# A change to a kernel

A Trainium2 kernel in raw Bass. Each change is traced through the code before it is run; then its result is given, and at the end why.

## The inputs

From the reference program:

~~~python
kernel_name = 'mk_recurrent_d1_jaxref_r4_81f34e'
~~~

The reference program's inputs, by name, type and shape:

~~~text
L0_attn_x: float32 [16, 512, 256]
L0_attn_conv_dw_w: float32 [256, 1, 3]
L0_attn_conv_dw_b: float32 [256]
L0_attn_conv_pw_w: float32 [256, 256]
L0_attn_conv_pw_b: float32 [256]
L0_attn_conv_norm_g: float32 [256]
L0_attn_gru_norm_g: float32 [256]
L0_attn_gru_w: float32 [512, 256]
L0_attn_ff_norm_g: float32 [256]
L0_attn_ff_w1: float32 [1024, 256]
L0_attn_ff_b1: float32 [1024]
L0_attn_ff_w2: float32 [256, 1024]
L0_attn_ff_b2: float32 [256]
L0_ffn_w_gate: float32 [704, 256]
L0_ffn_w_up: float32 [704, 256]
L0_ffn_w_down: float32 [256, 704]
~~~

## The kernel

This version passes the check below. Parts that the changes do not touch are left out, as marked.

~~~python
import concourse.bass as bass
from concourse import mybir
from contextlib import ExitStack
F32 = mybir.dt.float32
F32R = mybir.dt.float32r
BF16 = mybir.dt.bfloat16
I16 = mybir.dt.uint16
ALU = mybir.AluOpType
ACT = mybir.ActivationFunctionType
AX = mybir.AxisListType
P = 128
LN_EPS = 1e-5
NORM_FLOOR_SQ = 1e-24
FP4_BLOCK = 16
FP4_MAX = 6.0
SCALE_FLOOR = 1e-12
UNIT = 2.0 ** -63
HALF_CODE = 32
CODE_MASK = 0xFFC0
NUDGE = 1.0 + 2.0 ** -22
class Steps:
    def __init__(self, sem):
        self.sem, self.base, self.n = sem, 0, 0
    def start(self, base):
        self.base, self.n = base, 0
    def mark(self, instruction):
        self.n += 1
        instruction.then_inc(self.sem, 1)
        return self.base + self.n
def mixed_recurrent_kernel(nc, x, columns, pw_t, gru_t, w1_t, w2_t, w_gate, w_up, w_down, identity, out):
    B, L, D = x.shape
    T = L // P
    KD = D // P
    NF = w1_t.shape[1]
    KF = NF // P
    NI = w_gate.shape[0]
    HALF = NI // 2
    KI = -(-NI // P)
    LAST = NI - (KI - 1) * P
    NBD, NBI = D // FP4_BLOCK, NI // FP4_BLOCK
    NFULL = NI // P
    WT = 2 * NFULL + 1
    assert B % 2 == 0 and 2 * LAST == P and KD == 2 and T == 4
    ctx = ExitStack()
    with ctx:
        def sb(name, shape, dt=F32):
            return ctx.enter_context(nc.sbuf_tensor(name, shape, dt))
        def ps(name, shape, dt=F32):
            return ctx.enter_context(nc.psum_tensor(name, shape, dt))
        def sem(name):
            return ctx.enter_context(nc.semaphore(name))
# ... lines 52 to 82 left out
        xq_hi = sb("xq_hi", [P, KD, L], F32R)
        xq_lo = sb("xq_lo", [P, KD, L], F32R)
# ... lines 85 to 98 left out
        sl = sb("sl", [P, 2, HALF])
        hid = sb("hid", [P, T, NI])
# ... lines 101 to 116 left out
        gu_rows = hid[:].rearrange("p t n -> p (t n)")[:, 0:WT * D].rearrange("p (t d) -> p t d", d=D)
        gu_ps = ps("gu_ps", [P, 2, 2, 512])
        w_ps = ps("w_ps", [P, 4, 512])
        ld_x = sem("x_loaded")
# ... lines 121 to 154 left out
        bc_done = sem("bc_done")
        xs_ready = sem("xs_ready")
        xshi_ready = sem("xshi_ready")
        xslo_ready = sem("xslo_ready")
        gate_done = sem("gate_done")
        hidden_done = sem("hidden_done")
        coef_ready = sem("coef_ready")
# ... lines 162 to 166 left out
        gelu_ready = sem("gelu_ready")
        ff2_done = sem("ff2_done")
        sg_ready = sem("sg_ready")
        out_ready = sem("out_ready")
        last_ready = sem("last_ready")
        stored = sem("stored")
        gu_done = sem("gu_done")
        silu_ready = sem("silu_ready")
        hid_ready = sem("hid_ready")
        hq_ready = sem("hq_ready")
        hqt_done = sem("hqt_done")
        hqthi_ready = sem("hqthi_ready")
        hqtlo_ready = sem("hqtlo_ready")
        dn_done = sem("dn_done")
        g_ready = sem("g_ready")
        dve_step = sem("dve_step")
        pool_step = sem("pool_step")
        x_v = x.rearrange("b (t p) d -> b p t d", p=P)
        out_v = out.rearrange("b (t p) d -> b p t d", p=P)
        block = ctx.enter_context(nc.Block())
        scaled_weights = ((ld_gru, gru_f, gru_hi, gru_lo), (ld_w1, w1_f, w1_hi, w1_lo))
        def ff1_bank(j):
            return gu_ps[:, 1 - j // 2 % 2, j % 2, :]
        hqt_ps = (w_ps[:, 2:4, :].rearrange("p b n -> p (b n)")[:, 0:KI * P]
                  .rearrange("p (k n) -> p k n", n=P))
        def weight_places(p, dst):
            bank = w_ps[:, 2 + p % 2, :].rearrange("p (k t n) -> p k t n", k=KD, t=2)
            places = []
            for t in range(min(2, WT - 2 * p)):
                r = 2 * p + t
                if r < 2 * NFULL:
                    at = r // NFULL * NI + r % NFULL * P
                    places.append((dst[:, :, at:at + P], bank[:, :, t, :]))
                else:
                    for u in range(2):
                        at = u * NI + NFULL * P
                        places.append((dst[:, :, at:at + LAST], bank[:, :, t, u * LAST:(u + 1) * LAST]))
            return places
        def over_chunks(engine, body):
            body(0, 0, False, True)
            with engine.Fori(0, (B - 2) // 2) as i:
                body(i * 2 + 1, 1, True, True)
                body(i * 2 + 2, 0, True, True)
            return body(B - 1, 1, True, False)
        @block.sync
        def _(sp):
# ... lines 213 to 222 left out
            def load(c):
                sp.wait_ge(xn_ready, c)
                sp.dma_start(x_in[:], x_v[c]).then_inc(ld_x, 16)
            def store(c):
                sp.wait_ge(out_ready, c + 1)
                sp.dma_start(out_v[c], o[:]).then_inc(stored, 16)
# ... lines 229 to 240 left out
        def _(pool):
# ... lines 242 to 246 left out
            def layernorm_scales(c, base):
                steps.start(base)
                pool.wait_ge(stats_ready, c + 1)
                TT = nc.gpsimd.tensor_tensor
                TT(rstd[:], ln_in[:], neg_half[:], ALU.pow).then_inc(rstd_ready, 1)
                pool.wait_ge(rstd_ready, c + 1)
                n = steps.mark(TT(rms_t[:, 1, :], rms_t[:, 0, :], rstd[:], ALU.mult))
                pool.wait_ge(pool_step, n)
                n = steps.mark(TT(rms_t[:, 2, :], rms_t[:, 1, :], rstd[:], ALU.mult))
                pool.wait_ge(pool_step, n)
                TT(rms0[:], rms_t[:, 2, :], neg_half[:], ALU.pow).then_inc(rms0_ready, 1)
            def rms_scale(n):
                pool.wait_ge(ss_ready, n + 1)
                nc.gpsimd.tensor_tensor(inv_rms[:], ss_row[:], neg_half[:], ALU.pow).then_inc(inv_ready, 1)
            def output_sum(c, parity):
                pool.wait_ge(sg_ready, T * (c + 1))
                pool.wait_ge(xres_ready, 16 * (c + 1))
                nc.gpsimd.tensor_tensor(o[:], o[:], x_res[:, parity], ALU.add).then_inc(out_ready, 1)
            layernorm_scales(0, 1)
            for j, (_, src, hi, lo) in enumerate(scaled_weights):
                for k in range(KD):
                    pool.wait_ge(whi_ready, KD * j + k + 1)
                    nc.gpsimd.tensor_tensor(lo[:, k, :], src[:, k, :], hi[:, k, :].bitcast(F32),
                                            ALU.subtract).then_inc(wlo_ready, 1)
            def body(c, parity, tail, front):
                rms_scale(c * 2)
                if front:
                    layernorm_scales(c + 1, 1 + (c + 1) * 2)
                rms_scale(c * 2 + 1)
                if tail:
                    output_sum(c - 1, 1 - parity)
            over_chunks(pool, body)
        @block.vector
        def _(dve):
            V = nc.vector
            steps = Steps(dve_step)
            def blocks(ap, nb):
                return ap.rearrange("p (b k) -> p b k", k=FP4_BLOCK)
            def spread(ap, nb):
                return ap.unsqueeze(2).to_broadcast([P, nb, FP4_BLOCK])
            def fp4_scales(src, nb):
                am, scale, wide, inv = q_amax[:, 0:nb], q_scale[:, 0:nb], q_wide[:, 0:nb], q_inv[:, 0:nb]
                s = steps.mark(V.tensor_reduce(am, blocks(src, nb), AX.X, ALU.max, apply_absolute_value=True))
                dve.wait_ge(dve_step, s)
                s = steps.mark(V.tensor_scalar(wide, am, NUDGE / FP4_MAX / UNIT, SCALE_FLOOR * NUDGE / UNIT,
                                               ALU.mult, ALU.max))
                V.tensor_scalar(scale, am, 1.0 / FP4_MAX / UNIT, SCALE_FLOOR / UNIT, ALU.mult, ALU.max)
                dve.wait_ge(dve_step, s)
                return steps.mark(V.reciprocal(inv, wide))
            def fp4_ratios(src, nb, scales):
                dve.wait_ge(dve_step, scales)
                return steps.mark(V.scalar_tensor_tensor(blocks(q_y[:, 0:nb * FP4_BLOCK], nb), blocks(src, nb),
                                                         UNIT, spread(q_inv[:, 0:nb], nb), ALU.mult, ALU.mult))
            def fp4_round(nb, ratios):
                n = nb * FP4_BLOCK
                high_half = q_y[:, 0:n].bitcast(I16).rearrange("p (n h) -> p n h", h=2)[:, :, 1]
                dve.wait_ge(dve_step, ratios)
                s = steps.mark(V.tensor_scalar(q_e[:, 0:n], high_half, HALF_CODE, None, ALU.add))
                dve.wait_ge(dve_step, s)
                return steps.mark(V.tensor_scalar(q_m[:, 0:n], q_e[:, 0:n], CODE_MASK, None, ALU.bitwise_and))
            def fp4_values(dst, nb, rounded):
                dve.wait_ge(dve_step, rounded)
                return V.scalar_tensor_tensor(blocks(dst, nb), blocks(q_m[:, 0:nb * FP4_BLOCK].bitcast(BF16), nb),
                                              1.0 / UNIT, spread(q_scale[:, 0:nb], nb), ALU.mult, ALU.mult)
            def quantise(src, dst, nb):
                rounded = fp4_round(nb, fp4_ratios(src, nb, fp4_scales(src, nb)))
                return fp4_values(dst, nb, rounded)
            def front_moments(c):
                dve.wait_ge(ld_x, 16 * (c + 1))
                for t in range(T):
                    last = V.bn_stats(stats[:, t, :], x_in[:, t, :])
                s = steps.mark(last)
                dve.wait_ge(dve_step, s)
                V.memset(carrier[:], 0.0)
                for t in range(T):
                    last = V.bn_aggr(moments[:, t, :], stats[:, t, :])
                s = steps.mark(last)
                dve.wait_ge(dve_step, s)
                var = moments[:, :, 1]
                V.tensor_scalar(ln_in[:], var, 1.0, LN_EPS, ALU.mult, ALU.add)
                V.tensor_scalar(rms_t[:, 0, :], var, 1.0, NORM_FLOOR_SQ * LN_EPS / D, ALU.mult,
                                ALU.max).then_inc(stats_ready, 1)
            def front_rows(c):
                dve.wait_ge(rstd_ready, c + 1)
                dve.wait_ge(pw_done, KD * c)
                dve.wait_ge(xc_ready, c)
                for t in range(T):
                    last = V.tensor_scalar(xn[:, t, :], x_in[:, t, :], moments[:, t, 0:1],
                                           rstd[:, t:t + 1], ALU.subtract, ALU.mult)
                last.then_inc(xn_ready, 1)
                dve.wait_ge(xn_ready, c + 1)
            def front_fp4(c):
                dve.wait_ge(xqt_done, KD * c)
                flat = lambda a: a[:].rearrange("p t d -> p (t d)")
                quantise(flat(xn), flat(xq), T * NBD).then_inc(xq_ready, 1)
            def front_taps(c):
                for k in range(KD):
                    dve.wait_ge(y0_ready, KD * c + k + 1)
                    tap = lambda j: w_ps[:, k, 0:L - (2 - j)]
                    s = steps.mark(V.scalar_tensor_tensor(y[:, k, 1:L], tap(1), dww[:, k, 1:2], y[:, k, 1:L],
                                                          ALU.mult, ALU.add))
                    dve.wait_ge(dve_step, s)
                    V.scalar_tensor_tensor(y[:, k, 2:L], tap(0), dww[:, k, 0:1], y[:, k, 2:L],
                                           ALU.mult, ALU.add).then_inc(y_ready, 1)
            def front_fp4_low(c):
                for k in range(KD):
                    dve.wait_ge(xqhi_ready, KD * c + k + 1)
                    V.tensor_tensor(xq_lo[:, k, :], gu_ps[:, 1, k, :], xq_hi[:, k, :].bitcast(F32),
                                    ALU.subtract).then_inc(xqlo_ready, 1)
            def hidden(c, t, h):
                dve.wait_ge(silu_ready, 2 * T * c + 2 * t + h + 1)
                V.tensor_tensor(hid[:, t, h * HALF:(h + 1) * HALF], sl[:, h, :],
                                gu_ps[:, h, 1, 0:HALF], ALU.mult).then_inc(hid_ready, 1)
            def hidden_scales(c, t):
                dve.wait_ge(hid_ready, 2 * T * c + 2 * t + 2)
                return fp4_scales(hid[:, t, :], NBI)
            def hidden_values(c, t, rounded):
                dve.wait_ge(hqt_done, KD + T * c + t - 1)
                fp4_values(hq[:, t % 2, 0:NI], NBI, rounded).then_inc(hq_ready, 1)
            def hidden_low(c, t):
                dve.wait_ge(hqthi_ready, T * c + t + 1)
                dve.wait_ge(dn_done, T * c + t)
                V.tensor_tensor(hqt_lo[:], hqt_ps, hqt_hi[:].bitcast(F32), ALU.subtract).then_inc(hqtlo_ready, 1)
            def add_squares(n):
                dve.wait_ge(sq_ready, KD * (n + 1))
                V.tensor_tensor(sqs[:], sq[:, 0, :], sq[:, 1, :], ALU.add).then_inc(sqs_ready, 1)
            def clamp_sums(n, bank):
                dve.wait_ge(ss_done, n + 1)
                V.tensor_scalar(ss_row[:], bank[:, 0:T], 1.0 / D, NORM_FLOOR_SQ / D, ALU.mult,
                                ALU.max).then_inc(ss_ready, 1)
            def scaled(n, src, bank, ready):
                dve.wait_ge(bc_done, n + 1)
                dve.wait_ge(*ready)
                for k in range(KD):
                    V.tensor_tensor(xs[:, k, :], bank, src[:, k, :], ALU.mult).then_inc(xs_ready, 1)
            def scaled_low(n):
                for k in range(KD):
                    dve.wait_ge(xshi_ready, KD * n + k + 1)
                    V.tensor_tensor(xs_lo[:, k, :], xs[:, k, :], xs_hi[:, k, :].bitcast(F32),
                                    ALU.subtract).then_inc(xslo_ready, 1)
            def recurrence(c, k):
                dve.wait_ge(sigh_ready, KD * c + k + 1)
                V.scalar_tensor_tensor(cand[:, k, :], gu_ps[:, k, 1, :], 0.5, cand[:, k, :],
                                       ALU.add, ALU.max).then_inc(cand_ready, 1)
                dve.wait_ge(cand_ready, KD * c + k + 1)
                s = steps.mark(V.tensor_tensor(cand[:, k, :], cand[:, k, :], take[:, k, :], ALU.mult))
                dve.wait_ge(dve_step, s)
                s = steps.mark(V.tensor_tensor_scan(x2[:, k, :], keep[:, k, :], cand[:, k, :], 0.0,
                                                    ALU.mult, ALU.add))
                dve.wait_ge(dve_step, s)
                V.tensor_tensor(x2[:, k, :], x2[:, k, :], x1[:, k, :], ALU.add).then_inc(x2_ready, 1)
            def weight_low(p):
                dve.wait_ge(wqhi_ready, p + 1)
                for (lo, src), (hi, _) in zip(weight_places(p, gu_lo), weight_places(p, gu_hi)):
                    last = V.tensor_tensor(lo, src, hi.bitcast(F32), ALU.subtract)
                last.then_inc(wqlo_ready, 1)
            def output(c, t, bank):
                dve.wait_ge(ff2_done, T * c + t + 1)
                if t == 0:
                    dve.wait_ge(stored, 16 * c + 16)
                V.tensor_tensor(o[:, t, :], bank[:, 0:D], g[:, t, :], ALU.mult).then_inc(sg_ready, 1)
            V.memset(carrier[:], 0.0).then_inc(stored, 16)
            dve.wait_ge(ld_const, 32)
            s = steps.mark(V.tensor_scalar(gains[:], gains[:], 1.0, None, ALU.add))
            dve.wait_ge(dve_step, s)
            for k in range(KD):
                last = V.tensor_scalar(dww[:, k, :], dww[:, k, :], gains[:, 0, k:k + 1], None, ALU.mult)
            last.then_inc(small_ready, 1)
            dve.wait_ge(small_ready, 1)
# ... lines 416 to 432 left out
            def down_weight(e):
                dve.wait_ge(wqt_done, NFULL + e)
                quantise(dn_rows[:, e, :], hq[:, e, 0:NI], NBI).then_inc(wq_ready, 1)
            def down_weight_low(e):
                dve.wait_ge(dnhi_ready, e + 1)
                cut = slice(e * P, (e + 1) * P)
                V.tensor_tensor(dn_lo[:, :, cut], hqt_ps, dn_hi[:, :, cut].bitcast(F32),
                                ALU.subtract).then_inc(dnlo_ready, 1)
            prologue_steps = steps.n
            quant = 6
            chunk_steps = 4 * quant + 2 * KD + (2 + quant) + KD
            first_steps = chunk_steps - 2
            def body(c, parity, tail, front):
                steps.start(prologue_steps + first_steps + (c - 1) * chunk_steps if tail else prologue_steps)
                if tail:
                    hidden_values(c - 1, 1, fp4_round(NBI, steps.base))
                hidden(c, 0, 0)
                hidden(c, 0, 1)
                if tail:
                    scales = hidden_scales(c - 1, 2)
                hidden(c, 1, 0)
                add_squares(c * 2)
                if tail:
                    hidden_low(c - 1, 1)
                hidden(c, 1, 1)
                if tail:
                    ratios = fp4_ratios(hid[:, 2, :], NBI, scales)
                else:
                    down_weight(0)
                clamp_sums(c * 2, w_ps[:, 0, :])
                if tail:
                    rounded = fp4_round(NBI, ratios)
                hidden(c, 2, 0)
                if tail:
                    hidden_values(c - 1, 2, rounded)
                    scales = hidden_scales(c - 1, 3)
                hidden(c, 2, 1)
                if tail:
                    ratios = fp4_ratios(hid[:, 3, :], NBI, scales)
                    hidden_low(c - 1, 2)
                else:
                    down_weight_low(0)
                    down_weight(1)
                scaled(c * 2, x1, w_ps[:, 1, :], (x1_ready, KD * (c + 1)))
                if tail:
                    dve.wait_ge(dve_step, ratios)
                hidden(c, 3, 0)
                scaled_low(c * 2)
                if tail:
                    rounded = fp4_round(NBI, ratios)
                hidden(c, 3, 1)
                if tail:
                    hidden_values(c - 1, 3, rounded)
                else:
                    down_weight_low(1)
                if front:
                    front_moments(c + 1)
                recurrence(c, 0)
                if tail:
                    hidden_low(c - 1, 3)
                recurrence(c, 1)
                add_squares(c * 2 + 1)
                if tail:
                    output(c - 1, 0, w_ps[:, 0, :])
                clamp_sums(c * 2 + 1, gu_ps[:, 0, 0, :])
                if front:
                    front_rows(c + 1)
                scales = hidden_scales(c, 0)
                scaled(c * 2 + 1, x2, gu_ps[:, 0, 1, :], (x2_ready, KD * (c + 1)))
                scaled_low(c * 2 + 1)
                if tail:
                    output(c - 1, 1, w_ps[:, 1, :])
                ratios = fp4_ratios(hid[:, 0, :], NBI, scales)
                hidden_values(c, 0, fp4_round(NBI, ratios))
                if tail:
                    output(c - 1, 2, w_ps[:, 2, :])
                    output(c - 1, 3, w_ps[:, 3, :])
                if front:
                    front_fp4(c + 1)
                    front_taps(c + 1)
                ratios = fp4_ratios(hid[:, 1, :], NBI, hidden_scales(c, 1))
                hidden_low(c, 0)
                if front:
                    front_fp4_low(c + 1)
                    assert steps.n == (chunk_steps if tail else first_steps), steps.n
                return ratios
            ratios = over_chunks(dve, body)
            for t in range(1, T):
                if t > 1:
                    ratios = fp4_ratios(hid[:, t, :], NBI, hidden_scales(B - 1, t))
                hidden_values(B - 1, t, fp4_round(NBI, ratios))
                hidden_low(B - 1, t)
            for t in range(T):
                dve.wait_ge(g_ready, T * (B - 1) + t + 1)
                output(B - 1, t, gu_ps[:, t // 2, t % 2, :])
                dve.wait_ge(sg_ready, T * (B - 1) + t + 1)
                if t == 0:
# ... lines 530 to 532 left out
        def _(act):
            A = nc.scalar
# ... lines 535 to 537 left out
            act.dma_start(gru_f, gru_t.rearrange("(t p) n -> p t n", p=P)).then_inc(ld_gru, 16)
            def front_xc(c):
                act.wait_ge(xn_ready, c + 1)
                act.wait_ge(rms0_ready, c + 1)
                act.wait_ge(xct_done, KD * c)
                for t in range(T):
                    last = A.activation(xc[:, t, :], xn[:, t, :], ACT.Copy, scale=rms0[:, t:t + 1])
                last.then_inc(xc_ready, 1)
            def front_y(c):
                for k in range(KD):
                    act.wait_ge(xct_done, KD * c + k + 1)
                    act.wait_ge(pw_done, KD * c)
                    A.activation(y[:, k, :], w_ps[:, k, :], ACT.Identity, bias=biases[:, 0, k:k + 1],
                                 scale=dww[:, k, 2:3]).then_inc(y0_ready, 1)
            def front_xq(c):
                for k in range(KD):
                    act.wait_ge(xqt_done, KD * c + k + 1)
                    act.wait_ge(gu_done, 2 * T * c)
                    A.copy(xq_hi[:, k, :], gu_ps[:, 1, k, :]).then_inc(xqhi_ready, 1)
            def conv_residual(c):
                for k in range(KD):
                    act.wait_ge(pw_done, KD * c + k + 1)
                    act.wait_ge(x2_ready, KD * c)
                    A.activation(x1[:, k, :], w_ps[:, k, :], ACT.Identity,
                                 bias=biases[:, 1, k:k + 1]).then_inc(x1_ready, 1)
            def residual_squares(c):
                for k in range(KD):
                    act.wait_ge(pw_done, KD * c + k + 1)
                    act.wait_ge(sqs_ready, 2 * c)
                    act.wait_ge(xslo_ready, 2 * KD * c)
                    A.activation(sq[:, k, :], w_ps[:, k, :], ACT.Square,
                                 bias=biases[:, 1, k:k + 1]).then_inc(sq_ready, 1)
            def squares(n, ready, c, src):
                for k in range(KD):
                    act.wait_ge(ready, KD * c + k + 1)
                    act.wait_ge(sqs_ready, n)
                    act.wait_ge(xslo_ready, KD * n)
                    A.activation(sq[:, k, :], src[:, k, :], ACT.Square).then_inc(sq_ready, 1)
            def silu_gate(c, t, halves=(0, 1)):
                for h in halves:
                    n = 2 * T * c + 2 * t + h
                    act.wait_ge(gu_done, n + 1)
                    if not (isinstance(c, int) and n < 2):
                        act.wait_ge(hid_ready, n - 1)
                    A.activation(sl[:, h, :], gu_ps[:, h, 0, 0:HALF], ACT.Silu).then_inc(silu_ready, 1)
            def high_part(n, readers):
                for k in range(KD):
                    act.wait_ge(xs_ready, KD * n + k + 1)
                    act.wait_ge(*readers)
                    A.copy(xs_hi[:, k, :], xs[:, k, :]).then_inc(xshi_ready, 1)
            def hq_columns(c, t):
                act.wait_ge(hqt_done, KD + T * c + t + 1)
                act.wait_ge(dn_done, T * c + t)
                A.copy(hqt_hi[:], hqt_ps).then_inc(hqthi_ready, 1)
            def silu_f(c, t, bank=w_ps[:, 2, :]):
                act.wait_ge(dn_done, T * c + t + 1)
                if t == 0:
                    act.wait_ge(sg_ready, T * c)
                A.activation(g[:, t, :], bank[:, 0:D], ACT.Silu).then_inc(g_ready, 1)
            def gate(c, k):
                act.wait_ge(gate_done, KD * c + k + 1)
                act.wait_ge(x2_ready, KD * c)
                A.activation(keep[:, k, :], gu_ps[:, k, 0, :], ACT.Sigmoid, scale=-1.0)
                A.activation(take[:, k, :], gu_ps[:, k, 0, :], ACT.Sigmoid).then_inc(coef_ready, 1)
                act.wait_ge(hidden_done, KD * c + k + 1)
                A.activation(cand[:, k, :], gu_ps[:, k, 1, :], ACT.Sigmoid).then_inc(sigh_ready, 1)
            def biased_residual(c):
                for k in range(KD):
                    act.wait_ge(ff2_done, T * c)
                    A.activation(x2b[:, k, :], x2[:, k, :], ACT.Identity,
                                 bias=biases[:, 2, k:k + 1]).then_inc(x2b_ready, 1)
            def gelus(c, tiles):
                act.wait_ge(ff2_done, T * c)
                for j in tiles:
                    act.wait_ge(ff1_done, KF * c + j + 1)
                    A.activation(act1[:, j, :], ff1_bank(j), ACT.Gelu,
                                 bias=b1c[:, j:j + 1]).then_inc(gelu_ready, 1)
            def keep_x(c, parity):
                if not (isinstance(c, int) and c < 2):
                    act.wait_ge(out_ready, c - 1)
                act.wait_ge(xres_ready, 16 * c)
                act.dma_start(x_res[:, parity], x_v[c]).then_inc(xres_ready, 16)
            act.wait_ge(ld_const, 32)
            act.wait_ge(small_ready, 1)
            keep_x(0, 0)
            front_xc(0)
            front_y(0)
            for j, (load, src, _, _) in enumerate(scaled_weights):
# ... lines 626 to 639 left out
            def down_columns(e):
                act.wait_ge(hqt_done, e + 1)
                A.copy(dn_hi[:, :, e * P:(e + 1) * P], hqt_ps).then_inc(dnhi_ready, 1)
            def body(c, parity, tail, front):
                conv_residual(c)
                silu_gate(c, 0)
                if tail:
                    hq_columns(c - 1, 1)
                residual_squares(c)
                silu_gate(c, 1)
                if tail:
                    silu_f(c - 1, 1)
                silu_gate(c, 2)
                if tail:
                    hq_columns(c - 1, 2)
                else:
                    down_columns(0)
                high_part(c * 2, (ff1_done, KF * c))
                silu_gate(c, 3, (0,))
                if tail:
                    silu_f(c - 1, 2)
                else:
                    down_columns(1)
                silu_gate(c, 3, (1,))
                gate(c, 0)
                gate(c, 1)
                if tail:
                    hq_columns(c - 1, 3)
                squares(c * 2 + 1, x2_ready, c, x2)
                if tail:
                    silu_f(c - 1, 3)
                if front:
                    front_xc(c + 1)
                high_part(c * 2 + 1, (hidden_done, KD * (c + 1)))
                biased_residual(c)
                gelus(c, range(KF // 2))
                if front:
                    front_y(c + 1)
                gelus(c, range(KF // 2, KF))
                hq_columns(c, 0)
                if front:
                    front_xq(c + 1)
                silu_f(c, 0, w_ps[:, 2 if front else 0, :])
                if front:
                    keep_x(c + 1, 1 - parity)
            over_chunks(act, body)
# ... lines 686 to 689 left out
        def _(pe):
            M = nc.tensor
            def product(psum, left, right, first, last):
                if isinstance(left, tuple):
                    terms = ((left[0], right[0]), (left[0], right[1]), (left[1], right[0]))
                else:
                    terms = ((left, right),)
                for i, (l, r) in enumerate(terms):
                    done = M.matmul(psum, l, r, start=first and i == 0, stop=last and i == len(terms) - 1)
                return done
            def front_transposes(c, src, ready, k, bank, done):
                pe.wait_ge(ready, c + 1)
                for t in range(T):
                    last = M.transpose(bank[:, t * P:(t + 1) * P], src[:, t, k * P:(k + 1) * P], ident[:])
                last.then_inc(done, 1)
            def front_xc(c):
                for k in range(KD):
                    front_transposes(c, xc, xc_ready, k, w_ps[:, k, :], xct_done)
            def pointwise(c):
                for e in range(KD):
                    pe.wait_ge(y_ready, KD * (c + 1))
                    for t in range(T):
                        M.matmul(w_ps[:, e, t * P:(t + 1) * P], xn[:, t, e * P:(e + 1) * P], ident[:],
                                 is_transpose=True, start=t == 0, stop=False)
                    for k in range(KD):
                        last = product(w_ps[:, e, :], pw[:, k, e * P:(e + 1) * P], y[:, k, :], False, k == KD - 1)
                    last.then_inc(pw_done, 1)
            def gate_up(c, t, h):
                n = 2 * T * c + 2 * t + h
                if t == 0:
                    pe.wait_ge(xqhi_ready, KD * (c + 1))
                    pe.wait_ge(xqlo_ready, KD * (c + 1))
                    pe.wait_ge(gelu_ready, KF * c)
                else:
                    pe.wait_ge(hid_ready, n - 1)
                tok = slice(t * P, (t + 1) * P)
                for u in range(2):
                    cut = slice(u * NI + h * HALF, u * NI + (h + 1) * HALF)
                    for k in range(KD):
                        last = product(gu_ps[:, h, u, 0:HALF], (xq_hi[:, k, tok], xq_lo[:, k, tok]),
                                       (gu_hi[:, k, cut], gu_lo[:, k, cut]), k == 0, k == KD - 1)
                last.then_inc(gu_done, 1)
            def sum_squares(n, bank, free):
                pe.wait_ge(sqs_ready, n + 1)
                pe.wait_ge(*free)
                for t in range(T):
                    last = M.matmul(bank[:, t:t + 1], sqs[:, t * P:(t + 1) * P], ones[:, 0:1],
                                    start=True, stop=True)
                last.then_inc(ss_done, 1)
            def spread_scale(n, bank, free):
                pe.wait_ge(inv_ready, n + 1)
                pe.wait_ge(*free)
                for t in range(T):
                    last = M.transpose(bank[:, t * P:(t + 1) * P], inv_rms[:, t:t + 1].to_broadcast([P, P]),
                                       ident[:])
                last.then_inc(bc_done, 1)
            def hq_transposes(c, t, free):
                pe.wait_ge(hq_ready, T * c + t + 1)
                pe.wait_ge(*free)
                for k in range(KI):
                    last = M.transpose(w_ps[:, 2 + k // 4, k % 4 * P:(k % 4 + 1) * P],
                                       hq[:, t % 2, k * P:(k + 1) * P], ident[:])
                last.then_inc(hqt_done, 1)
            def down(c, t, bank=w_ps[:, 2, :]):
                pe.wait_ge(hqthi_ready, T * c + t + 1)
                pe.wait_ge(hqtlo_ready, T * c + t + 1)
                for k in range(KI):
                    last = product(bank[:, 0:D], (hqt_hi[:, k, :], hqt_lo[:, k, :]),
                                   (dn_hi[:, k, :], dn_lo[:, k, :]), k == 0, k == KI - 1)
                last.then_inc(dn_done, 1)
            def gru(c, k):
                pe.wait_ge(xshi_ready, KD * (2 * c + 1))
                pe.wait_ge(xslo_ready, KD * (2 * c + 1))
                pe.wait_ge(hid_ready, 2 * T * (c + 1) - 1 + k)
                for which, done in ((1, gate_done), (0, hidden_done)):
                    at = which * D + k * P
                    for q in range(KD):
                        last = product(gu_ps[:, k, 1 - which, :],
                                       (gru_hi[:, q, at:at + P], gru_lo[:, q, at:at + P]),
                                       (xs_hi[:, q, :], xs_lo[:, q, :]), q == 0, q == KD - 1)
                    last.then_inc(done, 1)
            def ff1(c, tiles):
                pe.wait_ge(xshi_ready, KD * (2 * c + 2))
                pe.wait_ge(xslo_ready, KD * (2 * c + 2))
                for j in tiles:
                    if j >= 4:
                        pe.wait_ge(gelu_ready, KF * c + j - 3)
                    for q in range(KD):
                        last = product(ff1_bank(j),
                                       (w1_hi[:, q, j * P:(j + 1) * P], w1_lo[:, q, j * P:(j + 1) * P]),
                                       (xs_hi[:, q, :], xs_lo[:, q, :]), q == 0, q == KD - 1)
                    last.then_inc(ff1_done, 1)
            def ff2(c, t, bank, free):
                pe.wait_ge(gelu_ready, KF * (c + 1))
                pe.wait_ge(x2b_ready, KD * (c + 1))
                if free:
                    pe.wait_ge(*free)
                tok = slice(t * P, (t + 1) * P)
                for k in range(KD):
                    M.matmul(bank[:, k * P:(k + 1) * P], x2b[:, k, tok], ident[:], is_transpose=True,
                             start=k == 0, stop=False)
                for j in range(KF):
                    last = product(bank[:, 0:D], act1[:, j, tok], w2[:, j, :], False, j == KF - 1)
                last.then_inc(ff2_done, 1)
            pe.wait_ge(ld_const, 32)
            front_xc(0)
            for k in range(KD):
                front_transposes(0, xq, xq_ready, k, gu_ps[:, 1, k, :], xqt_done)
            pe.wait_ge(ld_pw, 16)
            pointwise(0)
            for p in range(NFULL + 1):
                tiles = min(2, WT - 2 * p)
# ... lines 802 to 815 left out
            def down_weight(e):
                pe.wait_ge(wq_ready, NFULL + 2 + e)
                pe.wait_ge(dnlo_ready, e)
                for k in range(KI):
                    last = M.transpose(w_ps[:, 2 + k // 4, k % 4 * P:(k % 4 + 1) * P],
                                       hq[:, e, k * P:(k + 1) * P], ident[:])
                last.then_inc(hqt_done, 1)
            def body(c, parity, tail, front):
                gate_up(c, 0, 0)
                gate_up(c, 0, 1)
                if tail:
                    hq_transposes(c - 1, 1, (g_ready, T * c - 3))
                gate_up(c, 1, 0)
                gate_up(c, 1, 1)
                sum_squares(c * 2, w_ps[:, 0, :], (x1_ready, KD * (c + 1)))
                if tail:
                    down(c - 1, 1)
                gate_up(c, 2, 0)
                gate_up(c, 2, 1)
                spread_scale(c * 2, w_ps[:, 1, :], (x1_ready, KD * (c + 1)))
                if tail:
                    hq_transposes(c - 1, 2, (g_ready, T * c - 2))
                else:
                    down_weight(0)
                gate_up(c, 3, 0)
                if tail:
                    down(c - 1, 2)
                gate_up(c, 3, 1)
                if not tail:
                    down_weight(1)
                gru(c, 0)
                gru(c, 1)
                if tail:
                    hq_transposes(c - 1, 3, (g_ready, T * c - 1))
                    ff2(c - 1, 0, w_ps[:, 0, :], (ss_ready, 2 * c + 1))
                    down(c - 1, 3)
                sum_squares(c * 2 + 1, gu_ps[:, 0, 0, :], (coef_ready, KD * c + 1))
                if tail:
                    ff2(c - 1, 1, w_ps[:, 1, :], (xs_ready, KD * (2 * c + 1)))
                spread_scale(c * 2 + 1, gu_ps[:, 0, 1, :], (cand_ready, KD * c + 1))
                if tail:
                    ff2(c - 1, 2, w_ps[:, 2, :], (g_ready, T * c))
                    ff2(c - 1, 3, w_ps[:, 3, :], (hqtlo_ready, T * c))
                ff1(c, range(KF // 2))
                if not tail:
                    pe.wait_ge(dnlo_ready, KD)
                if front:
                    if tail:
                        pe.wait_ge(sg_ready, T * c - 2)
                    front_xc(c + 1)
                ff1(c, range(KF // 2, KF))
                hq_transposes(c, 0, (sg_ready, T * c))
                if front:
                    pe.wait_ge(gelu_ready, KF * c + KF - 2)
                    for k in range(KD):
                        front_transposes(c + 1, xq, xq_ready, k, gu_ps[:, 1, k, :], xqt_done)
                else:
                    ff2(c, 0, gu_ps[:, 0, 0, :], None)
                if front:
                    pointwise(c + 1)
                down(c, 0, w_ps[:, 2 if front else 0, :])
            over_chunks(pe, body)
            for t in range(1, T):
                hq_transposes(B - 1, t, (hqtlo_ready, T * (B - 1) + t))
                ff2(B - 1, t, gu_ps[:, t // 2, t % 2, :], None)
                if t >= 2:
                    pe.wait_ge(g_ready, T * (B - 1) + t - 1)
                down(B - 1, t, w_ps[:, t % 2, :])
def kernel(**inputs):
    import numpy as np
    import concourse.bacc as bacc
# ... lines 887 to 890 left out
    B, L, D = x.shape
    KD = D // P
    def as_columns(v):
        return v.reshape(-1, P).T
    taps = a["attn_conv_dw_w"][:, 0, :].reshape(KD, P, 3).transpose(1, 0, 2).reshape(P, KD * 3)
    columns = np.concatenate([taps] + [as_columns(a[n]) for n in (
# ... lines 897 to 912 left out
    args = [nc.dram_tensor(n, v.shape, mb.dt.from_np(v.dtype), kind="ExternalInput").ap()
            for n, v in arrays.items()]
    out = nc.dram_tensor("out_dram", x.shape, mb.dt.float32, kind="ExternalOutput").ap()
    mixed_recurrent_kernel(nc, *args, out)
    result = run_bass_kernel_spmd(nc, [arrays], core_ids=[0])
    return result.results[0]["out_dram"]
~~~

## The check

Each version is built for the chip and then run in the instruction-level simulator with its race detector on. The run must end, and the outputs must be finite and agree with the reference within bounds. A version can fail by a data race, a semaphore race, a deadlock, NaN or inf, wrong values, a read of memory that it has not written, or a refusal by the build. The simulator fills memory that was never written with NaN and refuses most reads of bytes that still belong to an earlier tile. The race detector takes semaphore waits and drains, with what follows from them, as order. Queue order serves between TensorE's matmuls and transposes, except in the row-tile case below; on another engine it does not order a compute instruction's write after an earlier compute instruction's read, whatever the distance. It also counts as data races, when nothing orders them, two engines on one PSUM bank and 32-partition quadrant, reads included; two matmuls from different row tiles of one tiling mode into one bank and quadrant; and two Pool instructions in which different Q7 cores both read or both write the same 16 partitions, the cores being counted from each operand's start partition. A wait on an engine's compute instruction covers its earlier compute instructions. Most reads of SBUF or PSUM bytes last written under another tensor's name are refused, padding included.

## Change 1, to the kernel above

~~~diff
--- before.py
+++ after.py
@@ -189,6 +189,8 @@
             return gu_ps[:, 1 - j // 2 % 2, j % 2, :]
         hqt_ps = (w_ps[:, 2:4, :].rearrange("p b n -> p (b n)")[:, 0:KI * P]
                   .rearrange("p (k n) -> p k n", n=P))
+        def ff2_place(c, t):
+            return t + 1 if t < 2 or isinstance(c, int) and c == B - 1 else 6 - t
         def weight_places(p, dst):
             bank = w_ps[:, 2 + p % 2, :].rearrange("p (k t n) -> p k t n", k=KD, t=2)
             places = []
@@ -353,12 +355,13 @@
                     dve.wait_ge(xqhi_ready, KD * c + k + 1)
                     V.tensor_tensor(xq_lo[:, k, :], gu_ps[:, 1, k, :], xq_hi[:, k, :].bitcast(F32),
                                     ALU.subtract).then_inc(xqlo_ready, 1)
-            def hidden(c, t, h):
-                dve.wait_ge(silu_ready, 2 * T * c + 2 * t + h + 1)
-                V.tensor_tensor(hid[:, t, h * HALF:(h + 1) * HALF], sl[:, h, :],
-                                gu_ps[:, h, 1, 0:HALF], ALU.mult).then_inc(hid_ready, 1)
+            def hidden(c, t):
+                dve.wait_ge(silu_ready, T * c + t + 1)
+                dve.wait_ge(gu_done, 2 * (T * c + t) + 2)
+                V.tensor_tensor(hid[:, t, :].rearrange("p (h n) -> p h n", h=2), sl[:],
+                                gu_ps[:, 1, :, 0:HALF], ALU.mult).then_inc(hid_ready, 1)
             def hidden_scales(c, t):
-                dve.wait_ge(hid_ready, 2 * T * c + 2 * t + 2)
+                dve.wait_ge(hid_ready, T * c + t + 1)
                 return fp4_scales(hid[:, t, :], NBI)
             def hidden_values(c, t, rounded):
                 dve.wait_ge(hqt_done, KD + T * c + t - 1)
@@ -401,7 +404,7 @@
                     last = V.tensor_tensor(lo, src, hi.bitcast(F32), ALU.subtract)
                 last.then_inc(wqlo_ready, 1)
             def output(c, t, bank):
-                dve.wait_ge(ff2_done, T * c + t + 1)
+                dve.wait_ge(ff2_done, T * c + ff2_place(c, t))
                 if t == 0:
                     dve.wait_ge(stored, 16 * c + 16)
                 V.tensor_tensor(o[:, t, :], bank[:, 0:D], g[:, t, :], ALU.mult).then_inc(sg_ready, 1)
@@ -446,15 +449,13 @@
                 steps.start(prologue_steps + first_steps + (c - 1) * chunk_steps if tail else prologue_steps)
                 if tail:
                     hidden_values(c - 1, 1, fp4_round(NBI, steps.base))
-                hidden(c, 0, 0)
-                hidden(c, 0, 1)
+                hidden(c, 0)
                 if tail:
                     scales = hidden_scales(c - 1, 2)
-                hidden(c, 1, 0)
                 add_squares(c * 2)
                 if tail:
                     hidden_low(c - 1, 1)
-                hidden(c, 1, 1)
+                hidden(c, 1)
                 if tail:
                     ratios = fp4_ratios(hid[:, 2, :], NBI, scales)
                 else:
@@ -462,35 +463,29 @@
                 clamp_sums(c * 2, w_ps[:, 0, :])
                 if tail:
                     rounded = fp4_round(NBI, ratios)
-                hidden(c, 2, 0)
+                hidden(c, 2)
                 if tail:
                     hidden_values(c - 1, 2, rounded)
-                    scales = hidden_scales(c - 1, 3)
-                hidden(c, 2, 1)
-                if tail:
-                    ratios = fp4_ratios(hid[:, 3, :], NBI, scales)
-                    hidden_low(c - 1, 2)
                 else:
                     down_weight_low(0)
                     down_weight(1)
                 scaled(c * 2, x1, w_ps[:, 1, :], (x1_ready, KD * (c + 1)))
                 if tail:
-                    dve.wait_ge(dve_step, ratios)
-                hidden(c, 3, 0)
+                    scales = hidden_scales(c - 1, 3)
                 scaled_low(c * 2)
-                if tail:
-                    rounded = fp4_round(NBI, ratios)
-                hidden(c, 3, 1)
-                if tail:
+                hidden(c, 3)
+                if tail:
+                    hidden_low(c - 1, 2)
+                    rounded = fp4_round(NBI, fp4_ratios(hid[:, 3, :], NBI, scales))
                     hidden_values(c - 1, 3, rounded)
                 else:
                     down_weight_low(1)
                 if front:
                     front_moments(c + 1)
                 recurrence(c, 0)
+                recurrence(c, 1)
                 if tail:
                     hidden_low(c - 1, 3)
-                recurrence(c, 1)
                 add_squares(c * 2 + 1)
                 if tail:
                     output(c - 1, 0, w_ps[:, 0, :])
@@ -505,8 +500,8 @@
                 ratios = fp4_ratios(hid[:, 0, :], NBI, scales)
                 hidden_values(c, 0, fp4_round(NBI, ratios))
                 if tail:
+                    output(c - 1, 3, w_ps[:, 3, :])
                     output(c - 1, 2, w_ps[:, 2, :])
-                    output(c - 1, 3, w_ps[:, 3, :])
                 if front:
                     front_fp4(c + 1)
                     front_taps(c + 1)
@@ -573,13 +568,10 @@
                     act.wait_ge(sqs_ready, n)
                     act.wait_ge(xslo_ready, KD * n)
                     A.activation(sq[:, k, :], src[:, k, :], ACT.Square).then_inc(sq_ready, 1)
-            def silu_gate(c, t, halves=(0, 1)):
-                for h in halves:
-                    n = 2 * T * c + 2 * t + h
-                    act.wait_ge(gu_done, n + 1)
-                    if not (isinstance(c, int) and n < 2):
-                        act.wait_ge(hid_ready, n - 1)
-                    A.activation(sl[:, h, :], gu_ps[:, h, 0, 0:HALF], ACT.Silu).then_inc(silu_ready, 1)
+            def silu_gate(c, t):
+                act.wait_ge(gu_done, 2 * (T * c + t) + 1)
+                act.wait_ge(hid_ready, T * c + t)
+                A.activation(sl[:], gu_ps[:, 0, :, 0:HALF], ACT.Silu).then_inc(silu_ready, 1)
             def high_part(n, readers):
                 for k in range(KD):
                     act.wait_ge(xs_ready, KD * n + k + 1)
@@ -655,21 +647,20 @@
                 else:
                     down_columns(0)
                 high_part(c * 2, (ff1_done, KF * c))
-                silu_gate(c, 3, (0,))
+                silu_gate(c, 3)
                 if tail:
                     silu_f(c - 1, 2)
                 else:
                     down_columns(1)
-                silu_gate(c, 3, (1,))
                 gate(c, 0)
                 gate(c, 1)
                 if tail:
                     hq_columns(c - 1, 3)
                 squares(c * 2 + 1, x2_ready, c, x2)
+                if front:
+                    front_xc(c + 1)
                 if tail:
                     silu_f(c - 1, 3)
-                if front:
-                    front_xc(c + 1)
                 high_part(c * 2 + 1, (hidden_done, KD * (c + 1)))
                 biased_residual(c)
                 gelus(c, range(KF // 2))
@@ -705,8 +696,8 @@
             def front_xc(c):
                 for k in range(KD):
                     front_transposes(c, xc, xc_ready, k, w_ps[:, k, :], xct_done)
-            def pointwise(c):
-                for e in range(KD):
+            def pointwise(c, parts=range(KD)):
+                for e in parts:
                     pe.wait_ge(y_ready, KD * (c + 1))
                     for t in range(T):
                         M.matmul(w_ps[:, e, t * P:(t + 1) * P], xn[:, t, e * P:(e + 1) * P], ident[:],
@@ -714,19 +705,20 @@
                     for k in range(KD):
                         last = product(w_ps[:, e, :], pw[:, k, e * P:(e + 1) * P], y[:, k, :], False, k == KD - 1)
                     last.then_inc(pw_done, 1)
-            def gate_up(c, t, h):
-                n = 2 * T * c + 2 * t + h
+            def gate_up(c, t, u):
                 if t == 0:
                     pe.wait_ge(xqhi_ready, KD * (c + 1))
                     pe.wait_ge(xqlo_ready, KD * (c + 1))
                     pe.wait_ge(gelu_ready, KF * c)
-                else:
-                    pe.wait_ge(hid_ready, n - 1)
+                elif u == 0:
+                    pe.wait_ge(silu_ready, T * c + t)
+                else:
+                    pe.wait_ge(hid_ready, T * c + t)
                 tok = slice(t * P, (t + 1) * P)
-                for u in range(2):
+                for h in range(2):
                     cut = slice(u * NI + h * HALF, u * NI + (h + 1) * HALF)
                     for k in range(KD):
-                        last = product(gu_ps[:, h, u, 0:HALF], (xq_hi[:, k, tok], xq_lo[:, k, tok]),
+                        last = product(gu_ps[:, u, h, 0:HALF], (xq_hi[:, k, tok], xq_lo[:, k, tok]),
                                        (gu_hi[:, k, cut], gu_lo[:, k, cut]), k == 0, k == KD - 1)
                 last.then_inc(gu_done, 1)
             def sum_squares(n, bank, free):
@@ -760,7 +752,7 @@
             def gru(c, k):
                 pe.wait_ge(xshi_ready, KD * (2 * c + 1))
                 pe.wait_ge(xslo_ready, KD * (2 * c + 1))
-                pe.wait_ge(hid_ready, 2 * T * (c + 1) - 1 + k)
+                pe.wait_ge(*((silu_ready, T * (c + 1)), (hid_ready, T * (c + 1)))[k])
                 for which, done in ((1, gate_done), (0, hidden_done)):
                     at = which * D + k * P
                     for q in range(KD):
@@ -838,24 +830,24 @@
                 else:
                     down_weight(0)
                 gate_up(c, 3, 0)
+                gate_up(c, 3, 1)
                 if tail:
                     down(c - 1, 2)
-                gate_up(c, 3, 1)
-                if not tail:
+                else:
                     down_weight(1)
                 gru(c, 0)
                 gru(c, 1)
                 if tail:
                     hq_transposes(c - 1, 3, (g_ready, T * c - 1))
                     ff2(c - 1, 0, w_ps[:, 0, :], (ss_ready, 2 * c + 1))
+                    ff2(c - 1, 1, w_ps[:, 1, :], (xs_ready, KD * (2 * c + 1)))
+                sum_squares(c * 2 + 1, gu_ps[:, 0, 0, :], (coef_ready, KD * c + 1))
+                if tail:
                     down(c - 1, 3)
-                sum_squares(c * 2 + 1, gu_ps[:, 0, 0, :], (coef_ready, KD * c + 1))
-                if tail:
-                    ff2(c - 1, 1, w_ps[:, 1, :], (xs_ready, KD * (2 * c + 1)))
                 spread_scale(c * 2 + 1, gu_ps[:, 0, 1, :], (cand_ready, KD * c + 1))
                 if tail:
+                    ff2(c - 1, 3, w_ps[:, 3, :], (hqtlo_ready, T * c))
                     ff2(c - 1, 2, w_ps[:, 2, :], (g_ready, T * c))
-                    ff2(c - 1, 3, w_ps[:, 3, :], (hqtlo_ready, T * c))
                 ff1(c, range(KF // 2))
                 if not tail:
                     pe.wait_ge(dnlo_ready, KD)
@@ -872,8 +864,10 @@
                 else:
                     ff2(c, 0, gu_ps[:, 0, 0, :], None)
                 if front:
-                    pointwise(c + 1)
+                    pointwise(c + 1, (0,))
                 down(c, 0, w_ps[:, 2 if front else 0, :])
+                if front:
+                    pointwise(c + 1, (1,))
             over_chunks(pe, body)
             for t in range(1, T):
                 hq_transposes(B - 1, t, (hqtlo_ready, T * (B - 1) + t))
~~~

### Trace

1. The hunks in order.
- `ff2_place` is new: t=0,1 give 1,2; t=2,3 give 4,3 inside the loop and 3,4 for the last chunk.
- `hidden(c, t)` handles both halves in one instruction, reads `gu_ps[:, 1, :, 0:HALF]` and `sl[:]`, and counts `hid_ready` once per tile. `hidden_scales` waits T*c+t+1.
- `output` waits on `ff2_place`.
- The DVE `body` has merged hidden calls. Scales of (c-1,3) follow `scaled`, `hidden(c, 3)` follows `scaled_low`, and ratios of (c-1,3) follow `hidden_low(c - 1, 2)`. Both recurrences come before `hidden_low(c - 1, 3)`. Outputs 3 and 2 are swapped.
- `silu_gate` is one instruction over banks 0 and 1. The ACT `body` moves `front_xc` before `silu_f(c-1,3)`.
- `pointwise` gets parts. `gate_up(c, t, u)` writes `gu_ps[:, u, h]`. For k=0 the `gru` wait moves to `silu_ready`; for k=1 it stays on `hid_ready`, renumbered.
- The PE `body` reorders down 2, down 3, ff2 1, ff2 3 and ff2 2, and splits pointwise around `down(c,0)`.

2. Do the new gate/up counts protect the banks? With T=4, c=1, t=2, `gate_up(1,2,0)` waits `silu_ready` >= 6, which is the silu of tile 1, the last reader of banks 0 and 1. `gate_up(1,2,1)` waits `hid_ready` >= 6, the hidden of tile 1, the reader of banks 2 and 3. `silu_gate` waits `gu_done` >= 13, and the first product of tile 2 is number 13. Hidden waits 14. Each count matches its producer.

3. Is `sl` overwritten too early? `silu_gate(c,t)` waits `hid_ready` >= T*c+t, so the previous hidden has read it. For c=0, t=0 the value is 0 and there is no earlier reader. Closed.

4. Are the hidden operands legal? The output is [P,2,HALF], `sl` is [P,2,HALF] and PSUM is [P,2,HALF] with a bank stride. There is one PSUM input on VectorE, and every later dimension stays in its partition row. Closed.

5. Does `gru` collide with readers? `gru(c,0)` writes banks 0 and 1 after `silu_ready` T*(c+1). `gru(c,1)` writes banks 2 and 3 after `hid_ready` T*(c+1). Closed by the tuple in `gru`.

6. Now `hid[:, t, :]`, which is a single buffer with no parity. Tiles 2 and 3 of chunk c-1 are still to be quantised during chunk c. For tile 2 the ratios of (c-1,2) are issued, and `fp4_round(NBI, ratios)` waits `dve_step` for them before `hidden(c, 2)` writes. That tile is safe.

7. Tile 3, c=1 (tail). The new DVE order is:
- `scales = hidden_scales(c - 1, 3)` reads `hid[:,3]` of chunk 0;
- `scaled_low(c * 2)`;
- `hidden(c, 3)` writes all of `hid[:,3]` with chunk 1;
- `hidden_low(c - 1, 2)`;
- `fp4_ratios(hid[:, 3, :], NBI, scales)` reads `hid[:,3]`.

The old code issued the ratios before `hidden(c, 3, 0)` and guarded the write with `dve.wait_ge(dve_step, ratios)`. Both the position and the wait are gone. The ratios for chunk 0, tile 3 now come after the write of chunk 1, tile 3.

8. Is that read at least ordered after the write? `fp4_ratios` waits `dve_step` >= scales, and that step is the reciprocal issued before `hidden(c, 3)`. The write increments `hid_ready`, and the DVE does not wait on T*c+4 before the read; `hidden_scales(c, 3)` comes only in the next trip.

Could the waits of `hidden_low(c-1,2)` cover it? `hqthi_ready` >= 4(c-1)+3 comes from `hq_columns(c-1,2)`, issued on ACT before `silu_gate(c,3)`, so it precedes hidden(c,3). `dn_done` >= 4(c-1)+2 comes from `down(c-1,1)`, before `gate_up(c,2,0)`. Neither depends on `hidden(c,3)`.

The write and the following read therefore have no semaphore between them. The Trainium skill's VectorE page says the DRAIN does not make a same-engine read after write safe and that such a pair needs a semaphore, though it reports that one intervening op removed the stale read on silicon. The detector's stated order is waits and drains, and none stands here.

9. What values follow? On the queue's nominal order, chunk 0's tile 3 is quantised from chunk 1's hidden values with chunk 0's scales, then goes through `hidden_values(c - 1, 3, ...)` to the down projection and the gate of the output. Finite but wrong values would remain even if the race were not reported.

10. Does a deadlock come earlier? For c=1, `hidden(1,3)` needs `gate_up(1,3,1)` and `silu_gate(1,3)`. The latter follows `high_part(2)`, which needs `scaled`, issued earlier. PE before `gate_up(1,3,*)` needs `hq_ready` for (0,2), also issued earlier. `down(0,2)` follows `gate_up(1,3,1)` and needs `hidden_low(0,2)`, which comes after `hidden(1,3)`. No cycle.

11. ACT `front_xc(c+1)` before `silu_f(c-1,3)`: it needs `front_rows(c+1)`, which needs only `output(c-1,0)` and the clamp. PE's `ff2(c-1,0)`, `sum_squares` and `down(c-1,3)` need none of that silu. No cycle.

12. Does `output(c-1,3)` read `g[:,3]` early, since `ff2(c-1,3)` no longer follows a `g_ready` T*c wait? `scaled_low(c*2+1)` waited `xshi_ready` from `high_part(c*2+1)`, issued on ACT after `silu_f(c-1,3)`, and a wait on an engine's compute instruction covers its earlier compute instructions. Closed. The `ff2_done` counts 3 and 4 match the new PE order.

13. Step counts: a tail trip still has four quantisations of `hid` tiles of 6 marks, and its other marks are unchanged, so the assertion holds. The pointwise split touches bank 1 of `w_ps` while `down(c,0)` uses bank 2. Closed.

14. Weighing: the swapped pair on `hid[:,3]` occurs in every tail trip. It is first met as an unordered write and read of the same bytes on VectorE, inside the run. The wrong values of step 9 would only be seen at the final comparison. The forecast is a data race, with wrong values as the alternative should the detector take queue order for this pair.

Verdict before the run: it fails with a data race (chance of passing: 3 in 100).

### Result

The version failed with a data race.

~~~text
RaceCondition: Single-core race (core 0)
READ(hid) without proper synchronization with prior op WRITE(hid) which is DVE instruction #204, but this READ is only synchronized with DVE instructions through #201.
Prior Instruction I-687 : DVE TensorTensor wait:S[gu_done]>=R[DVE_tmp_684] out=[dt.float32@hid_set+2112:[[2816, 128], [1, 704]]] in=[dt.float32@sl_set:[[704, 128], [1, 704]], dt.float32@gu_ps_set+1024:[[2048, 128], [512, 2], [1, 352]]] op=AluOpType.mult  update:S[hid_ready]++1
Current Instruction I-694 : DVE TensorScalarPtr wait:S[dve_step]>=R[DVE_tmp_691] out=[dt.float32@q_y_set:[[1024, 128], [1, 704]]] in=[dt.float32@hid_set+2112:[[2816, 128], [1, 704]], 0.00000000000000000010842021724855044, dt.float32@q_inv_set:[[64, 128], [1, 44], [0, 16]]] op0=AluOpType.mult reverse0=False op1=AluOpType.mult reverse1=False apply_transpose=False is_tensor_scalar_addr=False is_scalar_tensor_tensor=True is_tensor_tensor_scan=False negate_second_output=False  update:S[dve_step]++1
~~~

## Trying a fix

Step 7 found this fault. I-687 is its `hidden(c, 3)` and I-694 its `fp4_ratios` on `hid[:, 3, :]`, both at `hid_set+2112`, which is 3 * 704. The write is DVE instruction #204, while the read's `dve_step` wait reaches only #201.

~~~diff
--- before.py
+++ after.py
@@ -474,8 +474,11 @@
                     scales = hidden_scales(c - 1, 3)
                 scaled_low(c * 2)
+                if tail:
+                    ratios = fp4_ratios(hid[:, 3, :], NBI, scales)
+                    dve.wait_ge(dve_step, ratios)
                 hidden(c, 3)
                 if tail:
                     hidden_low(c - 1, 2)
-                    rounded = fp4_round(NBI, fp4_ratios(hid[:, 3, :], NBI, scales))
+                    rounded = fp4_round(NBI, ratios)
                     hidden_values(c - 1, 3, rounded)
                 else:
~~~

The old tile 3 is read before `hidden(c, 3)`, and the wait on `ratios` orders the overwrite after that read. Rounding still uses `q_y`, which nothing writes in between. The marks keep their number and order, so the step assertion holds, and the new wait needs only earlier DVE work, so no cycle arises. Tiles 0 to 2 already have such waits. The remaining risk is a fault elsewhere in the reordered tail that this race hid. Chance of passing: 86 in 100.

The patched version passed the check.

The pass confirms that the reordered tail builds, ends and agrees with the reference in the simulator; the patched version was not run on a chip. The patch cures the fault, since the old tile 3 is read before it is overwritten. The ratios of that tile no longer follow `hidden(c, 3)` and `hidden_low(c - 1, 2)`; the merged halves, the other moves and the pointwise split stay. The printed code shows no other tile with the same slip.

## Why change 1 failed

By the check's text only waits and drains, with what follows from them, order such a pair, since queue order serves between TensorE's matmuls and transposes, except in the row-tile case, and not between two compute instructions on VectorE. Before the change the old ratios were issued first, and `dve.wait_ge(dve_step, ratios)` held the write back until they had read the tile.

A chip would be harmed. Even in strict queue order, chunk c-1's tile 3 would be quantised from chunk c's values (not run). A wait placed between the write and the read would only have ordered this pair; the wrong values would have remained (not run).

The trace in hindsight. Steps 7 and 8 decided it, and both hold: the read placed behind the overwrite, then no wait that covers the write.

Step 11 is false where it says `front_rows(c+1)` "needs only `output(c-1,0)` and the clamp". `front_rows` itself waits on `rstd_ready`, `pw_done` and `xc_ready`, and `hidden_low(c - 1, 3)` and `add_squares(c * 2 + 1)` also stand before it on the queue.

The result settles step 14's doubt whether queue order would be accepted for this pair: it was not. The wrong values of step 9 were not run. The patched version's pass supports the closures of steps 2 to 5 and 10 to 13 in the simulator only, and no hunk was tested alone.

To carry over. When calls on a buffer without parity are reordered in a loop that overlaps chunks, check that each last read of the previous chunk's tile is issued, and waited for, before the next chunk's write to it.
